# A change to a kernel

A Trainium2 kernel in raw Bass. Each change is traced through the code before it is run; then its result is given, and at the end why.

## The inputs

The reference program's inputs, by name, type and shape:

~~~text
x: float32 [8, 128, 256]
ctx_2048: float32 [8, 128, 256]
g_xattn: float32 [2]
g_ffn: float32 [2]
L0_xattn_ssm_kernel: float32 [16, 256]
L0_xattn_D: float32 [16]
L0_ffn_base_W: float32 [256, 256]
L0_ffn_router_W: float32 [32, 256]
L0_ffn_A: float32 [64, 256]
L0_ffn_B: float32 [256, 64]
L0_ffn_biases: float32 [64]
L1_xattn_wq: float32 [256, 256]
L1_xattn_bq: float32 [256]
L1_xattn_wkv: float32 [512, 256]
L1_xattn_bkv: float32 [512]
L1_xattn_wp: float32 [256, 256]
L1_xattn_bp: float32 [256]
L1_ffn_gate: float32 [8, 256]
L1_ffn_expert_bias: float32 [8]
L1_ffn_w1: float32 [8, 128, 256]
L1_ffn_w2: float32 [8, 256, 128]
L1_ffn_w3: float32 [8, 128, 256]
L1_ffn_shared_w1: float32 [128, 256]
L1_ffn_shared_w2: float32 [256, 128]
L1_ffn_shared_w3: float32 [128, 256]
~~~

## The kernel

This version passes the check below. Parts that the changes do not touch are left out, as marked.

~~~python
from contextlib import ExitStack
import concourse.bass as bass
from concourse import mybir
F32 = mybir.dt.float32
BF16 = mybir.dt.bfloat16
ALU = mybir.AluOpType
ACT = mybir.ActivationFunctionType
AX = mybir.AxisListType
P = 128
VW = 32
NB = 8
DM = 256
# ... lines 13 to 16 left out
NE, HID = 8, 128
GT = 4
NG = NB // GT
# ... lines 20 to 34 left out
G_AT = EB_AT + NE
# ... lines 36 to 44 left out
def build(nc, x, ctxr, kern, consts, rows, cols, wff, bt, wkv, wqp, gate, w1, w3, w2, sw1, sw3, sw2, out):
    with ExitStack() as ctx:
# ... lines 47 to 50 left out
        PS = ctx.enter_context(nc.psum_tensor("PS", [P, 8, 512], F32))
# ... lines 52 to 79 left out
        SWPB = sb("SWPB", [P, DM])
        BPG = sb("BPG", [P, DM])
        ONES = sb("ONES", [P, P])
        SM = sb("SM", [P, 512])
        I = CON[:, 0:P]
# ... lines 85 to 115 left out
        W1 = t(NL * NE * HID, BF16).rearrange("p (k e n) -> p k e n", k=NL, e=NE)
        W3 = t(NL * NE * HID, BF16).rearrange("p (k e n) -> p k e n", k=NL, e=NE)
        W2 = t(NE * DM, BF16).rearrange("p (e n) -> p e n", e=NE)
# ... lines 119 to 121 left out
        GW = t(NL * NE).rearrange("p (k n) -> p k n", k=NL)
        HST = t(512)
# ... lines 124 to 146 left out
        Y = t(2 * DM).rearrange("p (a d) -> p a d", a=2)
# ... lines 148 to 156 left out
        HS = t(2 * 512).rearrange("p (a n) -> p a n", a=2)
        HT = t(2 * 512, BF16).rearrange("p (a n) -> p a n", a=2)
        AM, AS, AR = SM[:, 0:8], SM[:, 8:16], SM[:, 16:24]
        OM, OS, OR = SM[:, 24:32], SM[:, 32:40], SM[:, 40:48]
# ... lines 161 to 163 left out
        GE, GE1, GS, GM = (take(GT * NE).rearrange("p (b n) -> p b n", b=GT) for _ in range(4))
        GR, GL = (take(GT * NS).rearrange("p (b n) -> p b n", b=GT) for _ in range(2))
        GG = take(NB * NE).rearrange("p (b n) -> p b n", b=NB)
# ... lines 167 to 237 left out
        o_n, o_q, o_tr, o_ev, o_mm, o_y, x3 = (sem(n) for n in (
# ... lines 239 to 242 left out
            "o_mm",
            "o_y",
            "x3"))
        o_sc = sem("o_sc")
        y_d, x3_d = sem("y_d"), sem("x3_d")
        m_ln, m_rs, m_z, m_tr, m_zt, m_gl, m_ge, m_gt = (sem(n) for n in (
            "m_ln",
            "m_rs",
            "m_z",
            "m_tr",
            "m_zt",
            "m_gl",
            "m_ge",
            "m_gt"))
        e_xb, e_h, e_si, e_ht, e_acc = (sem(n) for n in (
            "e_xb",
            "e_h",
            "e_si",
            "e_ht",
            "e_acc"))
        m_rp = sem("m_rp")
        e_xa, e_xd = sem("e_xa"), sem("e_xd")
        e_td = [sem("e_td%d" % n) for n in range(XS)]
        x4, stored = sem("x4"), sem("stored")
        last_si, last_ht, last_acc = sem("last_si"), sem("last_ht"), sem("last_acc")
        PREP = 9
        FOLD0 = 2
        FOLD_H = 10
        WARM = 26
        FRT = 8
        AZT = 5
        ONT = 6
        LATE = 3
        MGT = 2 * GT + 4
        block = ctx.enter_context(nc.Block())
        AB = NL * NB
        CTH = CT[:, :, :, :].rearrange("p a b n -> p (a b) n")
        QTH = QT[:, :, :, :].rearrange("p a b n -> p (a b) n")
        def q_bank(b):
            return PS[:, 4 + b // 2, DM * (b % 2):DM * (b % 2) + DM]
        def upper(eng, h, lo=0, hi=AB):
            k = CTH[:, lo:hi, HD0 * h:HD0 * h + HD0]
            return eng.tensor_tensor(KV[:, h % RING, lo:hi, 0:32].rearrange("p c (i j) -> p c i j", i=4),
                                     k[:, :, 0:4].unsqueeze(3).to_broadcast([P, hi - lo, 4, 8]),
                                     k.unsqueeze(2).to_broadcast([P, hi - lo, 4, 8]), ALU.mult)
        def lower(eng, h, lo=0, hi=AB):
            k = CTH[:, lo:hi, HD0 * h + 4:HD0 * h + 8]
            return eng.tensor_tensor(KV[:, h % RING, lo:hi, 32:48].rearrange("p c (i j) -> p c i j", i=4),
                                     k.unsqueeze(3).to_broadcast([P, hi - lo, 4, 4]),
                                     k.unsqueeze(2).to_broadcast([P, hi - lo, 4, 4]), ALU.mult)
        def f_bank(b):
            return 5 if b == NB - 1 else 2 + b % 2
        def v_bank(b):
            return 5 if b < NB - 2 else 4
        def a_bank(b):
            return 4 if b < 2 else 6
        def o_bank(b):
# ... lines 300 to 306 stand in the diff
        UNITS = NG * (NE + 1)
        HALF = DM
        def gates_done(g):
            return MGT * (g + 1) - g
        def expert(v):
            return v - v // (NE + 1) - 1
        def unit(u):
            return u + 1 + u // NE
        @block.sync
        def _(sp):
            def lags(n, src):
                lo, hi = TC[n], TC[n + 1]
                sp.dma_start(T[:, lo:hi, :], bass.AP(src.tensor, lo * 384, [[1, P], [384, hi - lo], [1, 2 * P]])
                             ).then_inc(L["k%d" % n], 16)
            def rows_in(n):
                sp.dma_start(X[:, GT * n:GT * n + GT, :], x[:, GT * n:GT * n + GT, :]).then_inc(L["x%d" % n], 16)
            rows_in(0)
            rows_in(1)
            sp.dma_start(CT[:, 0, :, :], ctxr[:, 0, :, :]).then_inc(L["ctx"], 16)
            lags(0, kern)
            sp.dma_start(CT[:, 1, :, :], ctxr[:, 1, :, :]).then_inc(L["ctx1"], 16)
            sp.wait_ge(L["lag"], 16)
            lags(1, lagged)
            lags(2, lagged)
            lags(3, lagged)
            sp.dma_start(WKV[:, :, :], wkv).then_inc(L["wkv"], 16)
            sp.dma_start(WFF[:, :, :], wff).then_inc(L["wff"], 16)
            sp.dma_start(BT[:, :], bt).then_inc(L["bt"], 16)
            sp.dma_start(WST[:, 0, :].rearrange("p (k e n) -> p k e n", k=NL, e=NE), w1).then_inc(L["w1"], 16)
            sp.dma_start(WST[:, 1, :].rearrange("p (k e n) -> p k e n", k=NL, e=NE), w3).then_inc(L["w3"], 16)
            sp.wait_ge(wcast, 1)
            sp.dma_start(WST[:, 0, :].rearrange("p (e n) -> p e n", e=NE), w2).then_inc(L["w2"], 16)
            for name, dst, src in (("gate", GW, gate), ("sw1", SW1, sw1), ("sw3", SW3, sw3)):
                sp.dma_start(dst, src).then_inc(L[name], 16)
            sp.dma_start(SW2, sw2).then_inc(L["sw2"], 16)
            def store(b):
                sp.wait_ge(x4, b + 1)
                sp.dma_start(out[b], X[:, b, :]).then_inc(stored, 16)
            for u in range(NG * NE):
                if u == 0:
                    sp.wait_ge(a_pv, NB)
                sp.wait_ge(e_xb, 2 * (u + 1))
                sp.wait_ge(e_xa, u + 1)
                sp.wait_ge(e_xd, u + 1)
                if u >= XS:
                    sp.wait_ge(e_h, 2 * (unit(u - XS) + 1))
# ... lines 353 to 358 left out
        def _(pool):
# ... lines 360 to 383 left out
            def block_keys(b):
# ... lines 385 to 390 left out
                elif b > 2:
                    pool.wait_ge(a_s, b - 2)
                for c in range(2):
                    nc.gpsimd.tensor_tensor(KBD[:, b % 2, c], KT[:, c, b, :].unsqueeze(1).to_broadcast([P, 2, P]),
                                            MASK.unsqueeze(2).to_broadcast([P, 2, P]), ALU.mult).then_inc(kbd, 1)
# ... lines 396 to 398 left out
            def finish(b):
                pool.wait_ge(o_y, b + 1)
                nc.gpsimd.tensor_tensor(Y[:, b % 2, :], Y[:, b % 2, :], SWPB[:, :], ALU.mult).then_inc(o_sc, 1)
                pool.wait_ge(o_sc, b + 1)
                nc.gpsimd.tensor_tensor(X[:, b, :], Y[:, b % 2, :], XPB[:, b, :], ALU.add).then_inc(x3, 1)
# ... lines 404 to 408 left out
            def expert_rows(u):
                g, e = divmod(u, NE)
# ... lines 411 to 415 left out
                for j in range(2):
                    b = GT * g + j
                    nc.gpsimd.tensor_scalar(XB[:, u % XS, j, :], MX[:, b, :], GG[:, b, e:e + 1], 1.0,
                                            ALU.mult, ALU.mult).then_inc(e_xb, 1)
# ... lines 420 to 444 left out
            for b in range(2, NB):
# ... lines 446 to 448 left out
                if b >= 5:
                    finish(b - 5)
            for b in range(NB - 5, NB - LATE):
                finish(b)
# ... lines 453 to 461 left out
            for u in range(5, NG * NE):
                expert_rows(u)
        @block.scalar
        def _(act):
# ... lines 466 to 497 left out
            for n, (name, src, dst) in enumerate((("w1", WST[:, 0, :], W1), ("w3", WST[:, 1, :], W3),
                                                  ("w2", WST[:, 0, :], W2))):
                act.wait_ge(L[name], 16)
                shape = (dst.rearrange("p k e n -> p (k e n)") if n < 2 else dst.rearrange("p e n -> p (e n)"))
# ... lines 502 to 515 left out
            nc.scalar.activation(SWPB[:, :], PS[:, 7, 0:DM], ACT.Copy, scale=TG[:, 1:2]).then_inc(v_dg, 1)
# ... lines 517 to 536 left out
                act.wait_ge(f_mm, b + 1)
                nc.scalar.activation(FE[:, b % 2, :], PS[:, 6 + b % 2, 0:32], ACT.Exp, scale=-1.0
                                     ).then_inc(f_ex, 1)
            def f_mev(b):
                act.wait_ge(f_mt, b + 1)
                nc.scalar.activation(FMT[0:NR, b % 2, :], PS[0:NR, f_bank(b), 0:P], ACT.Copy, scale=LORA
                                     ).then_inc(f_me, 1)
            def a_rstd(b):
                rstd(a_ln, 2 * (b + 1), b, b + 1, a_rs, 2 * b)
            def a_zq_(b):
                act.wait_ge(a_z, AZT * (b + 1))
                nc.scalar.activation(AQ[:, b % 2, :], AT_[:, b % 2, :], ACT.Copy, bias=-ROUND).then_inc(a_zq, 1)
            def a_zt_(b):
                act.wait_ge(a_tr, b + 1)
                nc.scalar.copy(AQT[:, b % 2, :, :],
                               PS[:, a_bank(b), 0:P].bitcast(BF16).rearrange("p (k n) -> p k n", k=NL)
                               ).then_inc(a_zt, 1)
            def a_q0_(b):
                act.wait_ge(a_mm, b + 1)
                nc.scalar.activation(Q0[:, b % 2, :], PS[:, a_bank(b), P:P + DM], ACT.Copy, scale=AS[:, b:b + 1]
                                     ).then_inc(a_q0, 1)
            def a_q_(b):
                act.wait_ge(a_qt, b + 1)
                for c in range(2):
                    nc.scalar.activation(AQH[:, b % 2, c, :], PS[:, a_bank(b), P * c:P * c + P], ACT.Identity,
                                         bias=COL[:, c:c + 1], scale=WS[:, c:c + 1]).then_inc(a_q, 1)
            def a_last_subtract(b):
                act.wait_ge(a_mx, 2 * b + 2)
                if b >= 2:
                    act.wait_ge(a_et, 4 * (b - 1))
                for j in range(4):
                    h = 12 + j
                    nc.scalar.activation(SS[:, b % 2, h, :], PS[:, 3, P * j:P * j + P], ACT.Identity,
                                         bias=MX1[:, b % 2, h:h + 1]).then_inc(a_sa, 1)
            def a_exp(b, k):
                act.wait_ge(a_et, 4 * b + k + 1)
                nc.scalar.activation(ET[:, b % 2, 4 * k:4 * k + 4, :],
                                     PS[:, 4 + k % 2, :].rearrange("p (h n) -> p h n", h=4), ACT.Exp
                                     ).then_inc(a_ex, 1)
            def o_pe_(b):
                act.wait_ge(a_pv, b + 1)
                nc.scalar.copy(OTS[:, b % 2, :], PS[:, 7, :]).then_inc(o_pe, 1)
            def o_q_(b):
                act.wait_ge(o_n, ONT * (b + 1))
# ... lines 581 to 590 stand in the diff
                act.wait_ge(o_tr, b + 1)
                nc.scalar.copy(OQT[:, b % 2, :, :],
                               PS[:, o_bank(b), 0:P].bitcast(BF16).rearrange("p (k n) -> p k n", k=NL)
                               ).then_inc(o_ev, 1)
            def m_rstd(b):
                rstd(m_ln, 2 * (b + 1), b, b + 1, m_rs, 2 * b)
            def m_zt_(b):
                act.wait_ge(m_tr, b + 1)
                nc.scalar.copy(MZT[:, b // GT, :, P * (b % GT):P * (b % GT) + P],
                               PS[:, 6, 0:DM].rearrange("p (k n) -> p k n", k=NL)).then_inc(m_zt, 1)
            def m_ge_(g):
                act.wait_ge(m_gl, g + 1)
                if g >= 1:
                    act.wait_ge(m_gt, gates_done(g - 1))
                logits = PS[:, 6, LOG:LOG + GT * NE].rearrange("p (b n) -> p b n", b=GT)
                if g == 0:
                    nc.scalar.activation(GE[:, :, :], logits, ACT.Exp, scale=-1.0).then_inc(m_ge, 1)
                else:
                    nc.scalar.activation(GE[:, :, :], logits, ACT.Tanh, scale=0.5).then_inc(m_ge, 1)
            for s in range(NB + 3):
                if 5 <= s <= 7:
                    a_rstd(s - 5)
                if s < NB:
                    f_rstd(s)
                if s == 0:
                    keys_out(0)
                if 1 <= s <= NB:
                    f_evac(s - 1)
                if 7 <= s <= 8:
                    a_q_(s - 7)
                if 2 <= s < NB:
                    values_out(s - 2)
                if s in (2, 4, 6):
                    keys_out(s // 2)
                if 6 <= s <= 7:
                    a_zt_(s - 6)
                if 1 <= s <= NB:
                    f_exp(s - 1)
                if 2 <= s <= NB + 1:
                    f_mev(s - 2)
                if 6 <= s <= 7:
                    a_q0_(s - 6)
                if 5 <= s <= 7:
                    a_zq_(s - 5)
            a_rstd(3)
            a_rstd(4)
            for s in range(NB):
# ... lines 638 to 654 left out
                    a_exp(s - 1, 1)
                if s >= 1:
                    a_last_subtract(s)
                if s + 2 < NB:
                    a_q_(s + 2)
                if 1 <= s < NB - 4:
                    a_rstd(s + 4)
                if s >= 1:
                    a_exp(s - 1, 2)
                    a_exp(s - 1, 3)
                if s >= 3:
                    o_ev_(s - 3)
                if s + 3 < NB:
                    a_zq_(s + 3)
                if s == NB - 1:
                    m_rstd(NB - 5)
                if s >= 3:
                    o_y_(s - 3)
                if s >= 1:
                    o_pe_(s - 1)
                if s >= 5:
                    m_zt_(s - 5)
            def last_rows(u):
                g, e = divmod(u, NE)
                b = GT * g + GT - 1
                act.wait_ge(m_gt, gates_done(g))
                if u == 0:
                    act.wait_ge(a_et, 4 * NB)
                if u >= XS:
                    act.wait_ge(e_td[u % XS], 16 * (u // XS))
                nc.scalar.activation(XB[:, u % XS, GT - 1, :], MX[:, b, :], ACT.Copy, scale=GG[:, b, e:e + 1]
                                     ).then_inc(e_xa, 1)
            def silu(v):
                act.wait_ge(e_h, 2 * v + 1)
                if v >= 2:
                    act.wait_ge(e_ht, v - 1)
                nc.scalar.activation(HS[:, v % 2, :], PS[:, 2 + 2 * (v % 2), :], ACT.Silu).then_inc(e_si, 1)
            a_exp(NB - 1, 0)
            o_q_(NB - 3)
            a_exp(NB - 1, 1)
            m_zt_(NB - 5)
            a_exp(NB - 1, 2)
            o_ev_(NB - 3)
# ... lines 698 to 716 stand in the diff
                if v == GE_AT:
                    m_ge_(1)
                for u in ROWS_AT.get(v, ()):
                    last_rows(u)
                if v in (1, 2, 3):
                    m_zt_(NB - 4 + v)
            v = UNITS - 1
            act.wait_ge(e_h, 2 * v + 1)
            act.wait_ge(e_ht, v - 1)
            for n in range(2):
                at = slice(HALF * n, HALF * n + HALF)
                nc.scalar.activation(HS[:, v % 2, at], PS[:, 2 + 2 * (v % 2), at], ACT.Silu).then_inc(last_si, 1)
        @block.vector
        def _(dve):
            V_ = nc.vector
            st = Steps(dve, ln0)
            def toeplitz(h):
                if h in TC:
                    dve.wait_ge(L["k%d" % TC.index(h)], 16)
                V_.scalar_tensor_tensor(T[:, h, 0:P], J, ROW[:, D_AT + h:D_AT + h + 1], T[:, h, 0:P],
                                        ALU.mult, ALU.add).then_inc(toep, 1)
            def q_out(b):
                dve.wait_ge(qtr, b + 2 - b % 2)
                V_.tensor_scalar(QT[:, :, b, :], q_bank(b).rearrange("p (a n) -> p a n", a=NL),
                                 TG[:, 0:1], None, ALU.mult).then_inc(qt, 1)
            def units_of(h):
                if h == 0:
                    dve.wait_ge(qt, GT)
                    dve.wait_ge(qt_a, GT)
                dve.wait_ge(conv, h + 1)
                at = 2 * (h % 3)
                C = PS[:, at:at + 2, :].rearrange("p a (b c) -> p (a b) c", b=NB)
                q = QTH[:, :, HD0 * h:HD0 * h + HD0]
                CU = C[:, :, 0:32].rearrange("p c (i j) -> p c i j", i=4)
                q1 = q[:, :, 4:8].unsqueeze(3).to_broadcast([P, AB, 4, 4])
                V_.tensor_tensor(PR[:, :, 0:4, h, :], CU, q[:, :, 0:4].unsqueeze(3).to_broadcast([P, AB, 4, 8]),
                                 ALU.mult).then_inc(prod, 1)
                V_.tensor_tensor(PR[:, :, 4:8, h, 0:4], CU[:, :, :, 4:8].rearrange("p c j i -> p c i j"), q1, ALU.mult
                                 ).then_inc(prod, 1)
                V_.tensor_tensor(PR[:, :, 4:8, h, 4:8], C[:, :, 32:48].rearrange("p c (i j) -> p c i j", i=4), q1,
                                 ALU.mult).then_inc(prod, 1)
            def stats(n):
                dve.wait_ge(L["x%d" % n], 16)
# ... lines 760 to 764 left out
            def shifts(n):
                dve.wait_ge(rstd0, 2 * n + 2)
                half = slice(GT * n, GT * n + GT)
                V_.scalar_tensor_tensor(NMR[:, half], MV[:, half, 0:1].rearrange("p a b -> p (a b)"), -1.0,
                                        RS[:, half], ALU.mult, ALU.mult).then_inc(nmr, 1)
# ... lines 770 to 785 left out
            s_tg.mark(V_.tensor_scalar(TG[:, :], TG[:, :], -2.0, 1.0, ALU.mult, ALU.add))
# ... lines 787 to 794 left out
            def scales(c):
                pr.wait()
                pr.mark(V_.tensor_scalar(WS[:, c:c + 1], WR[:, c:c + 1], 1.0 / QMAX, SMIN, ALU.mult, ALU.max))
# ... lines 798 to 818 left out
            def f_rows(b):
# ... lines 820 to 822 left out
                V_.tensor_scalar(FZ[:, b % 2, :], X[:, b, :], MV[:, b, 0:1], RS[:, b:b + 1], ALU.subtract, ALU.mult
                                 ).then_inc(f_z, 1)
            def f_route(b, k):
# ... lines 826 to 832 left out
                elif k == 1:
                    s.mark(V_.reciprocal(FS[:, a, :], FE1[:, a, :]))
                elif k == 2:
# ... lines 836 to 838 left out
                elif k == 3:
                    s.mark(V_.max(FM8[:, a, :], FL[:, a, :]))
                elif k == 4:
                    s.mark(V_.match_replace(FR[:, a, :], FM8[:, a, :], FL[:, a, :], GONE))
                elif k == 5:
                    s.mark(V_.scalar_tensor_tensor(FSP[:, a, :], FR[:, a, :], GONE, FL[:, a, :], ALU.is_equal,
                                                   ALU.mult, accum_out=FSUM[:, a:a + 1]))
                elif k == 6:
                    s.mark(V_.reciprocal(FRS[:, a:a + 1], FSUM[:, a:a + 1]))
                else:
                    s.mark(V_.scalar_tensor_tensor(FMG[:, a, :], PS[:, 6 + a, 32:96], FRS[:, a:a + 1],
                                                   FSP[:, a, :], ALU.mult, ALU.mult))
            def f_out(b):
                dve.wait_ge(f_lo, b + 1)
                V_.scalar_tensor_tensor(X[:, b, :], PS[:, 6 + b % 2, 96:352], TG[:, 2:3], X[:, b, :], ALU.mult,
# ... lines 854 to 862 left out
            def a_quant(b, k):
                a, s = b % 2, s_az
                s.wait()
                if k == 0:
                    dve.wait_ge(a_rs, 2 * (b + 1))
                    s.mark(V_.tensor_scalar(AZ[:, a, :], X[:, b, :], MV[:, b, 0:1], RS[:, b:b + 1],
                                            ALU.subtract, ALU.mult))
                elif k == 1:
                    s.mark(V_.tensor_reduce(AM[:, b:b + 1], AZ[:, a, :], AX.X, ALU.max, apply_absolute_value=True))
                elif k == 2:
                    s.mark(V_.tensor_scalar(AS[:, b:b + 1], AM[:, b:b + 1], 1.0 / QMAX, SMIN, ALU.mult, ALU.max))
                elif k == 3:
                    s.mark(V_.reciprocal(AR[:, b:b + 1], AS[:, b:b + 1]))
                else:
                    if b >= 2:
                        dve.wait_ge(a_zq, b - 1)
                    s.mark(V_.tensor_scalar(AT_[:, a, :], AZ[:, a, :], AR[:, b:b + 1], ROUND, ALU.mult, ALU.add))
# ... lines 880 to 895 left out
            def o_norm(b, k):
# ... lines 897 to 902 left out
                elif k == 1:
                    s.mark(V_.tensor_tensor(O[:, a, :].rearrange("p (h d) -> p h d", h=NH1), o[:, :, 0:16],
                                            RO[:, a, :].unsqueeze(2).to_broadcast([P, NH1, HD1]), ALU.mult))
                elif k == 2:
                    s.mark(V_.tensor_reduce(OM[:, b:b + 1], O[:, a, :], AX.X, ALU.max, apply_absolute_value=True))
                elif k == 3:
                    s.mark(V_.tensor_scalar(OS[:, b:b + 1], OM[:, b:b + 1], 1.0 / QMAX, SMIN, ALU.mult, ALU.max))
                elif k == 4:
                    s.mark(V_.reciprocal(OR[:, b:b + 1], OS[:, b:b + 1]))
                else:
                    if b >= 2:
                        dve.wait_ge(o_q, b - 1)
                    s.mark(V_.tensor_scalar(OT_[:, a, :], O[:, a, :], OR[:, b:b + 1], ROUND, ALU.mult, ALU.add))
            s_ml, s_mg = Steps(dve, m_ln), Steps(dve, m_gt)
            def m_stats(b, k):
                if k == 0:
                    if b < NB - LATE:
                        dve.wait_ge(x3, b + 1)
                    else:
                        dve.wait_ge(x3_d, b - (NB - LATE) + 1)
                    s_ml.mark(V_.bn_stats(ST6[:, b, :], X[:, b, :]))
                else:
                    s_ml.wait()
                    s_ml.mark(V_.bn_aggr(MV[:, b, :], ST6[:, b, :]))
            def m_rows(b):
                if b < GT:
                    dve.wait_ge(m_rs, 2 * (b + 1))
                else:
                    dve.wait_ge(m_rp, 2 * (b - GT + 1))
                V_.tensor_scalar(MX[:, b, :], X[:, b, :], MV[:, b, 0:1], RS[:, b:b + 1], ALU.subtract, ALU.mult
                                 ).then_inc(m_z, 1)
            def m_gates(g, k):
                s = s_mg
                s.wait()
                if k == 0 and g == 1:
                    dve.wait_ge(m_ge, g + 1)
                    s.mark(V_.tensor_scalar(GS[:, :, :], GE[:, :, :], 0.5, 0.5, ALU.mult, ALU.add))
                elif k == 1 and g == 1:
                    return
                elif k == 0:
                    dve.wait_ge(m_ge, g + 1)
                    s.mark(V_.tensor_scalar(GE1[:, :, :], GE[:, :, :], 1.0, None, ALU.add))
                elif k == 1:
                    s.mark(V_.reciprocal(GS[:, :, :], GE1[:, :, :]))
                elif k == 2:
                    s.mark(V_.tensor_tensor(GL[:, :, 0:NE], GS[:, :, :],
                                            ROW[:, EB_AT:EB_AT + NE].unsqueeze(1).to_broadcast([P, GT, NE]), ALU.add))
                elif k == 3:
                    for j in range(GT):
                        s.mark(V_.max(GM[:, j, :], GL[:, j, :]))
                elif k == 4:
                    for j in range(GT):
                        s.mark(V_.match_replace(GR[:, j, :], GM[:, j, :], GL[:, j, :], GONE))
                else:
                    s.mark(V_.scalar_tensor_tensor(GG[:, GT * g:GT * g + GT, :], GR[:, :, 0:NE], GONE, GS[:, :, :],
                                                   ALU.is_equal, ALU.mult))
# ... lines 959 to 999 left out
                if 4 <= s <= NB:
                    a_stats(s - 4, 1)
                if 5 <= s <= 7:
                    a_quant(s - 5, 3)
                    a_quant(s - 5, 4)
            for s in range(NB):
                norm, new, moe, ahead = s >= 2, s + 3 < NB, s >= 4, 1 <= s < NB - 4
                if s >= 1:
                    a_max(s, 0)
                    a_max(s, 1)
                    a_subtract(s, 0)
                a_subtract(s, 1)
                if s == 0:
                    f_out(NB - 1)
                if ahead:
                    a_stats(s + 4, 0)
                if norm:
                    o_norm(s - 2, 0)
                if ahead:
                    a_stats(s + 4, 1)
                if norm:
                    o_norm(s - 2, 1)
                if norm:
                    o_norm(s - 2, 2)
                if s >= 5:
                    m_rows(s - 5)
                if norm:
                    o_norm(s - 2, 3)
                if new:
                    a_quant(s + 3, 0)
                if norm:
                    o_norm(s - 2, 4)
                if new:
                    a_quant(s + 3, 1)
                if norm:
                    o_norm(s - 2, 5)
                if new:
                    a_quant(s + 3, 2)
                if moe:
                    m_stats(s - 4, 0)
                if new:
                    a_quant(s + 3, 3)
                if moe:
                    m_stats(s - 4, 1)
# ... lines 1044 to 1051 stand in the diff
            def third_rows(u):
                g, e = divmod(u, NE)
                b = GT * g + 2
                dve.wait_ge(m_gt, gates_done(g))
                if u == 0:
                    dve.wait_ge(a_et, 4 * NB)
                if u >= XS:
# ... lines 1059 to 1064 stand in the diff
            o_norm(NB - 2, 1)
            m_stats(NB - 4, 0)
            o_norm(NB - 2, 2)
            m_stats(NB - 4, 1)
            for k in range(3, 6):
                o_norm(NB - 2, k)
            for k in range(6):
                m_gates(0, k)
            third_rows(0)
            o_norm(NB - 1, 0)
            o_norm(NB - 1, 1)
            m_rows(NB - 4)
            o_norm(NB - 1, 2)
            finish(NB - 3)
            for k in range(3, 6):
                o_norm(NB - 1, k)
            third_rows(1)
# ... lines 1082 to 1095 stand in the diff
                        dve.wait_ge(last_si, n + 1)
                        V_.tensor_tensor(HT[:, v % 2, at], HS[:, v % 2, at], PS[:, 3 + 2 * (v % 2), at], ALU.mult
                                         ).then_inc(last_ht, 1)
                    for j in range(GT):
                        b = GT * g + j
                        dve.wait_ge(last_acc, j // 2 + 1)
# ... lines 1102 to 1119 stand in the diff
                if v == GE_AT + 1:
                    for k in range(4, 6):
                        m_gates(1, k)
                for u in ROWS_AT.get(v, ()):
                    third_rows(u)
                if v == NE + 1:
                    g = 0
                    dve.wait_ge(e_acc, NE + 1)
                    for j in range(GT):
                        b = GT * g + j
                        V_.scalar_tensor_tensor(X[:, b, :], acc(g, j),
                                                TG[:, 3:4], X[:, b, :], ALU.mult, ALU.add).then_inc(x4, 1)
        @block.tensor
        def _(pe):
            M = nc.tensor.matmul
            TR = nc.tensor.transpose
            def warm():
                M(PS[:, 3, 0:P], ONES[:, :], ONES[:, :], start=True, stop=True)
            def q_transposes(bs):
                for b in bs:
                    pe.wait_ge(z0, b + 1)
                    for a in range(NL):
                        ins = TR(q_bank(b)[:, P * a:P * a + P], Z0[:, b, P * a:P * a + P], I)
                    ins.then_inc(qtr, 1)
                    if b < GT:
                        warm()
            def convolve(h):
                if h < PLAIN:
                    pe.wait_ge(toep, h + 1)
                elif h in TC:
                    pe.wait_ge(L["k%d" % TC.index(h)], 16)
                if h == 0:
                    pe.wait_ge(kv_d, 2)
                else:
                    pe.wait_ge(kv_p, 2 * h + 2)
                if h == 2:
                    pe.wait_ge(qt, GT)
                if h >= 3:
                    pe.wait_ge(prod, 3 * (h - 2))
                kv = KV[:, h % RING, :, 0:48]
                at = 2 * (h % 3)
                one, two = (PS[:, k, :].rearrange("p (b c) -> p b c", b=NB)[:, :, 0:48] for k in (at, at + 1))
                M(one, T[:, h, 0:P], kv[:, 0:NB], start=True, stop=True)
                M(two, T[:, h, P:2 * P], kv[:, 0:NB], start=True, stop=False)
# ... lines 1164 to 1232 left out
            def f_dense(b):
# ... lines 1234 to 1236 left out
                elif b == 1:
# ... lines 1238 to 1253 left out
            def chain_free(s):
                if s >= 6:
                    pe.wait_ge(m_zt, s - 5)
                elif s >= 4:
                    pe.wait_ge(o_y, s - 3)
                elif s >= 1:
                    pe.wait_ge(a_q, 2 * (s + 2))
                elif s == 0:
                    pe.wait_ge(x2, NB - 1)
                elif s == -1:
# ... lines 1264 to 1301 left out
                for c in range(2):
                    for r in range(4):
                        rows = slice(VW * r, VW * r + VW)
                        ins = M(PS[:, r, 2 * P * c:2 * P * c + 2 * P], AQH[rows, b % 2, c, :],
                                KBD[rows, b % 2, c].rearrange("p s m -> p (s m)"), start=True, stop=True)
                ins.then_inc(a_s, 1)
            def a_turn(b, k):
                if k < 3:
                    pe.wait_ge(a_sub, 2 * b + k // 2 + 1)
                else:
                    pe.wait_ge(a_sa, 4 * (b + 1))
                if b == 0:
                    pe.wait_ge((vev, f_me)[k % 2], NB)
                if 4 * b + k >= 2:
                    pe.wait_ge(a_ex, 4 * b + k - 1)
                for h in range(4):
                    ins = TR(PS[:, 4 + k % 2, P * h:P * h + P], SS[:, b % 2, 4 * k + h, :], I)
                ins.then_inc(a_et, 1)
            def place(h):
                return 4 * (h % 8 // 2) + 2 * (h // 8) + h % 2
            def a_values(b, k):
                if b >= 1 and k == 0:
                    pe.wait_ge(o_n, ONT * (b - 1) + 2)
                elif k == 0:
                    pe.wait_ge(x2, NB)
                pe.wait_ge(a_ex, 4 * b + 2 * (k % 2) + 2)
                pe.wait_ge(v_b, b + 1)
                for n in range(4):
                    ins = M(PS[VW * n:VW * n + VW, 7, P * k:P * k + P], V[:, b, 4 * k + n, :],
                            ET[:, b % 2, place(4 * k + n), :], start=True, stop=True)
                if k == 3:
                    ins.then_inc(a_pv, 1)
            def o_rows(b):
                pe.wait_ge(o_pe, b + 1)
                for k in range(4):
                    ins = TR(PS[:, 7, P * k:P * k + P], OTS[:, b % 2, P * k:P * k + P], I)
                ins.then_inc(o_nt, 1)
            def o_transpose(b):
                pe.wait_ge(o_q, b + 1)
                if b + 5 < NB:
                    pe.wait_ge(a_q, 2 * (b + 6))
                elif b < NB - LATE:
                    chain_free(b + 3)
# ... lines 1345 to 1351 stand in the diff
                ins.then_inc(o_tr, 1)
            def o_project(b):
                pe.wait_ge(o_ev, b + 1)
                for k in range(NL):
                    ins = M(PS[:, o_bank(b), P:P + DM], OQT[:, b % 2, k, :], WQI[:, 1, k, :], start=(k == 0),
                            stop=(k == NL - 1))
                ins.then_inc(o_mm, 1)
            turn_sums(0)
            turn_sums(1)
            keys(0, 0)
            keys(0, 1)
            for s in range(NB + 3):
                if 2 <= s < NB:
                    values(s - 2, 0)
                if 1 <= s <= NB:
                    f_transpose(s - 1)
                if s >= 3:
                    f_lora(s - 3)
                if 2 <= s < NB:
                    values(s - 2, 1)
                if 7 <= s <= 8:
                    a_q_transpose(s - 7)
                if 1 <= s <= 6:
                    keys(1 + (s - 1) // 2, (s - 1) % 2)
                if 6 <= s <= 7:
                    a_transpose(s - 6)
                if 1 <= s <= NB:
                    f_dense(s - 1)
                if 2 <= s + 1 < NB:
                    turn_sums(s + 1)
                if 6 <= s <= 7:
                    a_project(s - 6)
                if NB <= s <= NB + 1:
                    first_scores(s - NB)
                if 2 <= s <= NB + 1:
                    f_mid_t(s - 2)
            def m_transpose(b):
                pe.wait_ge(m_z, b + 1)
                if b < NB - 5:
                    pe.wait_ge(o_y, b + 3)
                elif b == GT:
                    pe.wait_ge(m_ge, 1)
                else:
# ... lines 1395 to 1398 left out
            def m_logits(g, lo, hi):
                if g == 0:
                    pe.wait_ge(L["gate"], 16)
                pe.wait_ge(m_zt, GT * g + hi)
                for j in range(lo, hi):
                    for k in range(NL):
                        at = LOG + NE * j
                        ins = M(PS[:, 6, at:at + NE], MZT[:, g, k, P * j:P * j + P], GW[:, k, :],
                                start=(k == 0), stop=(k == NL - 1))
                if hi == GT:
                    ins.then_inc(m_gl, 1)
            for s in range(NB):
# ... lines 1411 to 1424 left out
                    values(NB - 1, 1)
                if s >= 1:
                    a_turn(s - 1, 1)
                if s + 2 < NB:
                    a_q_transpose(s + 2)
                if s >= 1:
                    a_turn(s - 1, 2)
                    a_turn(s - 1, 3)
                if s >= 1 and s + 1 < NB:
                    a_scores(s + 1)
                if s == NB - 1:
                    m_logits(0, 0, 2)
                if s >= 3:
                    o_transpose(s - 3)
                if s >= 1:
                    a_values(s - 1, 0)
                    a_values(s - 1, 2)
                if s >= 3:
                    o_project(s - 3)
                if s >= 1:
                    a_values(s - 1, 1)
                    a_values(s - 1, 3)
                if s >= 5:
                    m_transpose(s - 5)
            def e_hidden(v, n):
                g, e = divmod(v, NE + 1)
                if e >= 1 and n == 0:
                    pe.wait_ge(e_td[expert(v) % XS], 16 * (expert(v) // XS + 1))
                if v >= 2:
                    pe.wait_ge((e_si, e_ht)[n], v - 1)
                elif n == 0 and v == 0:
                    pe.wait_ge(a_sub, 2 * NB)
                    pe.wait_ge(a_sa, 4 * NB)
                elif n == 0:
                    pe.wait_ge(a_ex, 4 * NB)
                w, sw = ((W1, SW1), (W3, SW3))[n]
                for k in range(NL):
                    lhs = w[:, k, e - 1, :] if e >= 1 else sw[:, k, :]
                    rhs = XBT[:, expert(v) % XS, :, k, :] if e >= 1 else MZT[:, g, k, :]
                    ins = M(PS[:, 2 + 2 * (v % 2) + n, :], lhs, rhs, start=(k == 0), stop=(k == NL - 1))
                ins.then_inc(e_h, 1)
            def e_out(v):
                g, e = divmod(v, NE + 1)
# ... lines 1468 to 1474 stand in the diff
                    if e == 0 and g == 1 and j == 2:
                        pe.wait_ge(x4, 2)
                    if v == UNITS - 1 and j % 2 == 0:
                        pe.wait_ge(last_ht, j // 2 + 1)
                    src = HT[:, v % 2, :] if e >= 1 else HST
                    ins = M(acc(g, j), src[:, P * j:P * j + P],
                            W2[:, e - 1, :] if e >= 1 else SW2, start=(e == 0 and j % 2 == 0),
                            stop=(e == NE), skip_group_check=True)
                    if v == UNITS - 1 and j % 2 == 1:
                        ins.then_inc(last_acc, 1)
                if v < UNITS - 1:
                    ins.then_inc(e_acc, 1)
            pe.wait_ge(wcast, 3)
            for name in ("sw1", "sw3", "sw2"):
                pe.wait_ge(L[name], 16)
            a_turn(NB - 1, 0)
            a_turn(NB - 1, 1)
            o_rows(NB - 2)
            m_transpose(NB - 5)
            a_turn(NB - 1, 2)
            o_transpose(NB - 3)
            a_turn(NB - 1, 3)
            m_logits(0, 2, GT)
            o_project(NB - 3)
            for k in (0, 2, 1, 3):
                a_values(NB - 1, k)
            o_transpose(NB - 2)
            o_rows(NB - 1)
            o_project(NB - 2)
            e_hidden(0, 0)
            e_hidden(0, 1)
            o_transpose(NB - 1)
            m_transpose(NB - 4)
            o_project(NB - 1)
            e_hidden(1, 0)
            e_hidden(1, 1)
            for v in range(1, UNITS + 1):
                if v < UNITS:
# ... lines 1513 to 1523 stand in the diff
    import concourse.bacc as bacc
    from concourse.bass_utils import run_bass_kernel_spmd
    def chunks(w):
        return np.ascontiguousarray(w.reshape(-1, P, w.shape[-1]).transpose(1, 0, 2))
    i = {k: np.asarray(v) for k, v in inputs.items()}
    kp = np.zeros((NH0, 384), np.float32)
    kp[:, P - 1:P - 1 + DM] = i["L0_xattn_ssm_kernel"]
    kp[:, 383] = i["L0_xattn_D"]
    eye = np.eye(P, dtype=np.float32)
    mask = np.where(np.arange(P)[:, None] // HD1 % 2 == np.arange(2)[None], HD1 ** -0.5, 0.0)
    consts = np.concatenate([eye, eye[::-1], mask], 1)
    row = np.concatenate([i["L0_xattn_D"], i["L0_ffn_biases"], i["L1_xattn_bkv"][DM:], i["L1_xattn_bp"],
                          i["L1_ffn_expert_bias"], i["g_xattn"], i["g_ffn"]])[None]
    col = np.concatenate([i["L1_xattn_bq"].reshape(2, P).T, i["L1_xattn_bkv"][:DM].reshape(2, P).T], 1)
    a = {
        "x": i["x"].transpose(1, 0, 2),
        "ctxr": i["ctx_2048"].reshape(NB, P, NL, P).transpose(3, 2, 0, 1)[::-1],
        "kern": kp,
        "consts": consts.astype(np.float32),
        "rows": row,
        "cols": col,
        "wff": chunks(np.concatenate([i["L0_ffn_router_W"].T, i["L0_ffn_A"].T, i["L0_ffn_base_W"].T], 1)),
        "bt": i["L0_ffn_B"].T,
        "wkv": chunks(i["L1_xattn_wkv"].T)[::-1],
        "wqp": chunks(np.concatenate([i["L1_xattn_wq"], i["L1_xattn_wp"]], 0)),
        "gate": chunks(i["L1_ffn_gate"].T),
        "w1": i["L1_ffn_w1"].transpose(2, 0, 1).reshape(NL, P, NE, HID).transpose(1, 0, 2, 3),
        "w3": i["L1_ffn_w3"].transpose(2, 0, 1).reshape(NL, P, NE, HID).transpose(1, 0, 2, 3),
        "w2": i["L1_ffn_w2"].transpose(2, 0, 1),
        "sw1": chunks(i["L1_ffn_shared_w1"].T),
        "sw3": chunks(i["L1_ffn_shared_w3"].T),
        "sw2": i["L1_ffn_shared_w2"].T,
    }
    a = {k: np.ascontiguousarray(v) for k, v in a.items()}
    nc = bacc.Bacc("TRN2", target_bir_lowering=False, num_devices=1)
    args = [nc.dram_tensor(k, v.shape, mybir.dt.from_np(v.dtype), kind="ExternalInput").ap() for k, v in a.items()]
    y = nc.dram_tensor("y", _OUT[0], F32, kind="ExternalOutput").ap()
    build(nc, *args, y)
    r = run_bass_kernel_spmd(nc, [a], core_ids=[0])
    return r.results[0]["y"]
~~~

## The check

Each version is built for the chip and then run in the instruction-level simulator with its race detector on. The run must end, and the outputs must be finite and agree with the reference within bounds. A version can fail by a data race, a semaphore race, a deadlock, NaN or inf, wrong values, a read of memory that it has not written, or a refusal by the build. The simulator fills memory that was never written with NaN and refuses most reads of bytes that still belong to an earlier tile.

## Change 1, to the kernel above

~~~diff
--- before.py
+++ after.py
@@ -300,7 +300,7 @@
             return 6 if b < NB - LATE else (b - NB + LATE) % 2
         def acc(g, j):
             return PS[:, ((0, 1), (6, 0))[g][j // 2], DM * (j % 2):DM * (j % 2) + DM]
-        GE_AT = 5
+        GE_AT = 4
         LOG = 512 - GT * NE
         TC = [0, 2, 4, 10, NH0]
         PLAIN = 2
@@ -581,10 +581,8 @@
                 nc.scalar.activation(OQ[:, b % 2, :], OT_[:, b % 2, :], ACT.Copy, bias=-ROUND).then_inc(o_q, 1)
             def o_y_(b):
                 act.wait_ge(o_mm, b + 1)
-                if 2 <= b < NB - 1:
+                if b >= 2:
                     act.wait_ge(x3, b - 1)
-                elif b == NB - 1:
-                    act.wait_ge(x3_d, 1)
                 nc.scalar.activation(Y[:, b % 2, :], PS[:, o_bank(b), P:P + DM], ACT.Copy, scale=OS[:, b:b + 1]
                                      ).then_inc(o_y, 1)
             def o_ev_(b):
@@ -698,19 +696,16 @@
             a_exp(NB - 1, 3)
             m_ge_(0)
             o_q_(NB - 2)
-            o_y_(NB - 3)
             o_pe_(NB - 1)
             o_ev_(NB - 2)
             last_rows(0)
             nc.scalar.preload_act_table_set("silu_and_others")
-            o_y_(NB - 2)
             last_rows(1)
             silu(0)
             o_q_(NB - 1)
             last_rows(2)
             o_ev_(NB - 1)
             m_zt_(NB - 4)
-            o_y_(NB - 1)
             last_rows(3)
             for v in range(1, UNITS - 1):
                 silu(v)
@@ -1044,8 +1039,11 @@
                 if new:
                     a_quant(s + 3, 4)
             def finish(b):
-                dve.wait_ge(o_y, b + 1)
-                V_.tensor_tensor(Y[:, b % 2, :], Y[:, b % 2, :], SWPB[:, :], ALU.mult).then_inc(y_d, 1)
+                dve.wait_ge(o_mm, b + 1)
+                if b < NB - 1:
+                    dve.wait_ge(x3, b - 1)
+                V_.scalar_tensor_tensor(Y[:, b % 2, :], PS[:, o_bank(b), P:P + DM], OS[:, b:b + 1], SWPB[:, :],
+                                        ALU.mult, ALU.mult).then_inc(y_d, 1)
                 dve.wait_ge(xpb, b + 1)
                 dve.wait_ge(y_d, b - (NB - LATE) + 1)
                 V_.tensor_tensor(X[:, b, :], Y[:, b % 2, :], XPB[:, b, :], ALU.add).then_inc(x3_d, 1)
@@ -1059,6 +1057,13 @@
                     dve.wait_ge(e_td[u % XS], 16 * (u // XS))
                 V_.tensor_scalar(XB[:, u % XS, 2, :], MX[:, b, :], GG[:, b, e:e + 1], 1.0, ALU.mult, ALU.mult
                                  ).then_inc(e_xd, 1)
+            def product(v):
+                dve.wait_ge(e_h, 2 * v + 2)
+                dve.wait_ge(e_si, v + 1)
+                if v >= 2:
+                    dve.wait_ge(e_acc, v - 1)
+                dst = HT[:, v % 2, :] if v % (NE + 1) >= 1 else HST
+                V_.tensor_tensor(dst, HS[:, v % 2, :], PS[:, 3 + 2 * (v % 2), :], ALU.mult).then_inc(e_ht, 1)
             dve.wait_ge(ones_s, 4)
             m_rows(NB - 5)
             o_norm(NB - 2, 0)
@@ -1082,14 +1087,20 @@
             m_stats(NB - 3, 0)
             third_rows(2)
             m_stats(NB - 3, 1)
+            product(0)
             finish(NB - 2)
             m_stats(NB - 2, 0)
             third_rows(3)
             m_stats(NB - 2, 1)
-            for v in range(UNITS):
+            m_rows(NB - 3)
+            finish(NB - 1)
+            m_stats(NB - 1, 0)
+            m_rows(NB - 2)
+            m_stats(NB - 1, 1)
+            for v in range(1, UNITS):
                 g, e = divmod(v, NE + 1)
-                dve.wait_ge(e_h, 2 * v + 2)
                 if v == UNITS - 1:
+                    dve.wait_ge(e_h, 2 * v + 2)
                     dve.wait_ge(e_acc, v - 1)
                     for n in range(2):
                         at = slice(HALF * n, HALF * n + HALF)
@@ -1102,18 +1113,9 @@
                         V_.scalar_tensor_tensor(X[:, b, :], acc(g, j), TG[:, 3:4], X[:, b, :], ALU.mult, ALU.add
                                                 ).then_inc(x4, 1)
                     break
-                dve.wait_ge(e_si, v + 1)
-                if v >= 2:
-                    dve.wait_ge(e_acc, v - 1)
-                dst = HT[:, v % 2, :] if e >= 1 else HST
-                V_.tensor_tensor(dst, HS[:, v % 2, :], PS[:, 3 + 2 * (v % 2), :], ALU.mult).then_inc(e_ht, 1)
-                if v == 0:
-                    m_rows(NB - 3)
-                    finish(NB - 1)
-                    m_stats(NB - 1, 0)
-                    m_stats(NB - 1, 1)
-                if v in (1, 2):
-                    m_rows(NB - 3 + v)
+                product(v)
+                if v == 1:
+                    m_rows(NB - 1)
                 if v == GE_AT:
                     for k in range(4):
                         m_gates(1, k)
@@ -1345,7 +1347,7 @@
                 elif b < NB - 1:
                     pe.wait_ge(a_sub, 2 * NB - 1)
                 else:
-                    pe.wait_ge(o_y, NB - 2)
+                    pe.wait_ge(y_d, 1)
                 for k in range(NL):
                     at = 64 * k
                     ins = TR(PS[:, o_bank(b), at:at + 64].bitcast(BF16), OQ[:, b % 2, P * k:P * k + P], IDB[:, :])
@@ -1468,7 +1470,7 @@
                 if v < UNITS - 1:
                     pe.wait_ge(e_ht, v + 1)
                 if v == 0:
-                    pe.wait_ge(o_y, NB)
+                    pe.wait_ge(y_d, LATE)
                 elif e == 0:
                     pe.wait_ge(m_ge, NG)
                 for j in range(GT):
@@ -1513,11 +1515,13 @@
                     if v >= 2:
                         e_hidden(v, 0)
                         e_hidden(v, 1)
+                if v == GE_AT:
+                    m_logits(1, 3, GT)
                 e_out(v - 1)
                 if v in (1, 2, 3):
                     m_transpose(NB - 4 + v)
                 if v == GE_AT - 1:
-                    m_logits(1, 0, GT)
+                    m_logits(1, 0, 3)
 _OUT = ((8, 128, 256), "float32")
 def kernel(**inputs):
     import numpy as np
~~~

### Trace

1. Hunks in order.
 - `GE_AT` goes 5 to 4, which moves the second gate group on ACT, DVE and PE.
 - `o_y_` loses its `x3_d` branch.
 - ACT drops `o_y_(5)`, `o_y_(6)`, `o_y_(7)`.
 - DVE `finish` reads `PS[:, o_bank(b), P:P + DM]` itself, waits `o_mm` and `x3`, and raises `y_d`.
 - `product(v)` is factored out. `product(0)`, `m_rows(5..7)` and `finish(7)` move on DVE.
 - `o_transpose(7)` waits `y_d` 1, and `e_out(0)` waits `y_d` 3.
 - `m_logits(1, 0, GT)` becomes `(1, 0, 3)` at v = 3 and `(1, 3, GT)` at v = 4, in bank 6.

2. Counts of `o_y`. The remaining calls are `o_y_(s - 3)` for s = 3..7, so b = 0..4 and a total of 5. Printed waits: `chain_free` at s = 4, 5 needs 1, 2; `m_transpose` for b < 3 needs `b + 3`, at most 5; Pool `finish(b)` needs b + 1 for b up to 4, so 5. None exceeds 5. With b at most 4, the removed `x3_d` branch could not be taken.

3. New DVE `finish`. `o_bank` gives 0, 1, 0 for b = 5, 6, 7. `scalar_tensor_tensor` has one PSUM tensor, one SBUF tensor and a [P, 1] scalar `OS`; the Trainium skill limits VectorE to one PSUM tensor input, so it is legal. `OS` column b comes from `o_norm(b, 3)`, and `o_mm` b + 1 follows `o_ev`, `o_tr`, `o_q`, which waits `o_n`. `SWPB` was written by ACT much earlier; `o_mm` follows `o_ev` from that in-order queue, which covers it.

4. `Y` slots. `finish(5)` writes slot 1, last used by Pool `finish(3)`; `x3` ≥ 4 covers it. `finish(6)` writes slot 0 after `x3` ≥ 5, Pool `finish(4)`. `finish(7)` reuses slot 1 after DVE `finish(5)`, and waits no `x3`. Is the read by the earlier add finished? `m_stats(NB - 3, 0)` waits `x3_d` ≥ 1 before it on DVE, so the add has completed.

5. Banks 0 and 1. `o_transpose(7)` overwrites bank 0 after `y_d` ≥ 1, which is the PSUM read of `finish(5)`. `e_out(0)` writes `acc(0, j)` in banks 0, 1 after `y_d` ≥ `LATE` = 3, all three reads. Both replaced waits guard the actual reader.

6. Can `product(0)` ahead of `finish(6)` lock up? It needs `e_h` 2 and `e_si` 1. PE reaches `e_hidden(0, 1)` after `o_project(6)` and `o_rows(7)`, which need `o_ev_(6)` and `o_pe_(7)`; ACT does both before `silu(0)`. `o_q_(6)` needs `o_norm(6, 5)`, already issued on DVE. ACT's `last_rows(0)`, `last_rows(1)` need the group 0 gates, also issued earlier. `product(0)` proceeds.

7. `finish(7)` needs `o_mm` 8. PE's `o_transpose(7)` needs `o_q` 8 (from `o_norm(7, 5)`, before `product(0)`) and `y_d` 1 (before it too). `m_transpose(4)` needs `m_z` 5, from `m_rows(4)`, earlier. `o_ev_(7)` follows `silu(0)`, `o_q_(7)` and `last_rows(2)` on ACT. No cycle in printed lines. `m_rows(5)` and `m_rows(6)` need `m_rp` 4 and 6, whose producer is left out; their statistics are issued before them.

8. `product` itself carries the old waits: `e_h`, `e_si`, `e_acc` for v >= 2, with `HST` for v = 0 and v = 9. v = 1..16 run in the loop, and v = 17 breaks after its own `e_h` wait. `m_rows(7)` after `product(1)` needs `m_rp` 8, with `m_stats(7, 1)` already issued.

9. PE loop, v = 1: `e_out(0)`, then `m_transpose(5)`. v = 2: `e_hidden(2)`, `e_out(1)`, `m_transpose(6)`. v = 3: `e_hidden(3)`, `e_out(2)`, `m_transpose(7)`, and now `m_logits(1, 0, 3)` straight after, since `GE_AT - 1` is 3. v = 4: `e_hidden(4)`, `m_logits(1, 3, GT)`, `e_out(3)`.

10. What does the early half wait for? `pe.wait_ge(m_zt, GT * g + hi)` with g = 1, hi = 3 gives `m_zt` ≥ 7, which is met by `m_zt_(6)`. `MZT` columns for j = 0, 1, 2 are blocks 4, 5, 6, so the operands are ready.

11. Who else is in bank 6 then? The logits write `PS[:, 6, at:at + NE]`, with `LOG` = 512 - 32 = 480, so columns 480 to 504. ACT's `m_zt_(7)`, at v = 3 on its queue, reads `PS[:, 6, 0:DM]`, columns 0 to 256, on all partitions. It waits `m_tr` ≥ 8, raised by `m_transpose(7)`, the block just before the logits.

12. Is there an edge between that read and those matmuls? PE only requires `m_zt` 7; `m_zt_(7)` is the increment to 8. The old call used hi = 4 and waited 8, so the evacuation came first. Now block 7's transpose enables ACT's read while PE goes on to six matmuls into the same bank. ACT waits nothing that follows these matmuls. Neither side orders the other.

13. Do disjoint columns excuse it? The Trainium skill's PSUM page says two engines on one bank and quadrant at the same time collide even at disjoint columns, and asks for guarding by bank. The kernel's other code respects this: `m_logits(0, 0, 2)` precedes `m_transpose(2)` after `m_zt` ≥ 2, `m_logits(0, 2, GT)` waits 4 after `m_transpose(3)`, and `q_out` waits for both blocks of its bank through `qtr`. In group 0 the split was placed where no evacuation was pending; in group 1 it is not.

14. Could ACT always be done first by timing? ACT must finish `silu(3)` and possibly `last_rows` before `m_zt_(7)`, while PE needs only `m_zt` 7. If ACT is idle on `m_tr`, its read starts during the logits; if it lags, the matmuls may already be done. No printed semaphore excludes the overlap.

15. Later bank 6 uses: `m_logits(1, 3, GT)` waits `m_zt` 8, then raises `m_gl`; `m_ge_(1)` waits that at v = 4; `e_out(9)` waits `m_ge` ≥ `NG` before `acc(1, 0)` takes bank 6. Each `start` in the logits opens and closes its own k loop, so no partial sum is lost. DVE's `m_gates(1, 0..3)` after `product(4)` waits `m_ge` 2, with no backward dependence.

16. Weighing: the `o_y` move to DVE is closed by `y_d`, `x3` and `x3_d`, and no deadlock appears. The fault is the unordered pair on bank 6, PE `m_logits(1, 0, 3)` writing against ACT `m_zt_(7)` reading. Values would be right if the accesses missed each other, but a race detector that treats banks as the shared resource should report it. The forecast is a data race by PSUM bank conflict; the remaining doubt is whether disjoint columns are flagged.

Verdict before the run: it fails with a data race (chance of passing: 17 in 100).

### Result

The version failed with a data race.

~~~text
PsumBankConflict: PSUM bank conflict (core 0): Activation READ(PS) and the earlier PE WRITE(PS) both use PSUM bank 6, partitions 0-31, and nothing orders them: the earlier instruction is PE instruction #746 and engine Activation is only synchronized with PE instructions through #740.
Prior Instruction I-3026 :  PE Matmult out=[dt.float32@PS_set+3568:[[4096, 128], [1, 8]]] in=[dt.float32@R1_set+9992:[[12560, 128], [1, 8]], dt.float32@CT_set+1792:[[2048, 128], [1, 128]]] start_tensor_calc=False stop_tensor_calc=True tile_size=(128, 128) tile_position=(0, 0) 
Current Instruction I-904 : ACT TensorCopy wait:S[m_tr]>=8 out=[dt.float32@CT_set+1408:[[2048, 128], [512, 2], [1, 128]]] in=[dt.float32@PS_set+3072:[[4096, 128], [1, 256]]]  update:S[m_zt]++1
~~~

## Trying a fix

Step 12 found it. PE #746 is the last of the six logits matmuls: offset 3568 - 3072 gives column 496, j = 2. #740 is the transpose behind `m_tr` 8; I-904 is `m_zt_(7)`. Issuing these logits before that transpose puts them under its increment.

~~~diff
--- before.py
+++ after.py
@@ -1519,8 +1519,8 @@
                     m_logits(1, 3, GT)
                 e_out(v - 1)
+                if v == GE_AT - 1:
+                    m_logits(1, 0, 3)
                 if v in (1, 2, 3):
                     m_transpose(NB - 4 + v)
-                if v == GE_AT - 1:
-                    m_logits(1, 0, 3)
 _OUT = ((8, 128, 256), "float32")
 def kernel(**inputs):
~~~

The logits wait `m_zt` 7, so `m_zt_(6)` has left bank 6, and `m_tr` 8 now follows them on PE, which orders `m_zt_(7)`. The wait adds no cycle: `m_transpose(6)` is issued at v = 2. The transpose leaves columns 480 to 504 alone, as in group 0. The last logits still wait 8. Left-out lines and a fault hidden after v = 3 are the remaining risk. Chance of passing: 89 in 100.

The patched version passed the check.

The run confirms that the new order closes the reported pair and completes; the patched version was not run on a chip. The patch cures the fault. It gives up only having the block 7 transpose, and so its evacuation, ahead of the six matmuls. Waiting for `m_zt` 8 before them would also order the pair; that version was not run. Which columns that transpose writes rests on left-out lines of `m_transpose`; `m_zt_` reads columns 0 to 255.

## Why change 1 failed

The deciding rule is from the Trainium skill's PSUM page: accesses of two engines are to be ordered by bank and quadrant, even at disjoint columns. Before the change the single call had `hi` = `GT`, so its wait for `m_zt` ≥ 8 put all the logits after block 7's evacuation. If the two accesses overlap on a chip, that page gives `PSUM_COLLISION` and mostly wrong reads.

The trace in hindsight. Steps 10 to 12 hold and decided the case. The run settles the doubt left in step 16: the matmul named, on columns 496 to 503, against a read of columns 0 to 255 is still flagged, by bank. Step 14's timing question did not matter to the checker, which reported missing order. The `m_rp` producer in steps 7 and 8 is left out, so their freedom from deadlock rested partly on unseen lines; the patched version keeps those DVE moves and completes in the simulator.

To carry over. When a block of matmuls is split so that part runs earlier, recompute its semaphore threshold and check whether the semaphores still order it against every read or write that another engine makes in the same PSUM bank and quadrant, even at other columns.
